# A change to a kernel

A Trainium2 kernel in raw Bass. Each change is traced through the code before it is run; then its result is given, and at the end why.

## The inputs

The reference program's inputs, by name, type and shape:

~~~text
r_user_rep: float32 [512, 512]
r_indices: int32 [512, 50]
L0_rec_item_embeddings: float32 [12500, 512]
L0_rec_W_fuse: float32 [1024, 512]
L0_rec_b_fuse: float32 [512]
L0_rec_W_proj: float32 [512, 12500]
L0_rec_b_proj: float32 [12500]
~~~

## The kernel

This version passes the check below. Parts that the changes do not touch are left out, as marked.

~~~python
from contextlib import ExitStack
import concourse.bass as bass
from concourse import mybir
P = 128
F32 = mybir.dt.float32
F32R = mybir.dt.float32r
I32 = mybir.dt.int32
ALU = mybir.AluOpType
ACT = mybir.ActivationFunctionType
AX_X = mybir.AxisListType.X
TILES = 4
HK = 4
CHUNK = 500
RESIDENT = 7
ROUNDS = 9
UNITS = 7
SLOTS = (11, 11, 17, 17)
LISTING = 2
LISTED = 7
SORTED = 24
RING = 9
USES = tuple(n + (t < LISTING) for t, n in enumerate(SLOTS))
START = tuple(sum(USES[:t]) for t in range(TILES))
HOME_AT = (2, 2, 2, 2)
LAPS_AT = (8, 8, 7, 7)
DVE_FIRST = 7
PE_FIRST = SLOTS[0] - DVE_FIRST
PE_LAST = 0
AHEAD = 5
TURN_EVERY = RESIDENT + 1
HOME_AFTER = (0, 7, 6, 6)
FAR = 1024.0
OUT_SLOTS = 3
BIAS_AT = (4, 5, 6, 7, 0, 2, 3)
LO_ROW = 32
GATE = 7
def retrieval_scores(nc, user_t_in, indices, table, w_fuse, b_fuse, last_item, w_proj, b_proj, out):
    H, B = user_t_in.shape
    K = indices.shape[1] // TILES
    V = table.shape[0]
    CHUNKS = V // CHUNK
    LAST = V - 1
    COLUMNS = SORTED + K
    assert B == TILES * P and H == HK * P and V % CHUNK == 0 and CHUNKS == RESIDENT + 2 * ROUNDS
    assert max(SLOTS) + 2 < SORTED < K and AHEAD + 2 * (RESIDENT - 1) == SLOTS[-1] and SLOTS[0] + 2 + LISTED <= SORTED
    user_dram = user_t_in.rearrange("(k p) n -> k p n", p=P)
    wf_dram = w_fuse.rearrange("(s k p) n -> s p k n", s=2, p=P)
    bp_dram = b_proj.rearrange("(a v) -> a v", a=1)
    out_dram = out.rearrange("(t p) v -> t p v", p=P)
    out_pairs = out.rearrange("(q s p) v -> s p q v", q=2, s=2, p=P)
    with ExitStack() as ctx:
        def sb(name, shape, dt=F32):
            return ctx.enter_context(nc.sbuf_tensor(name, shape, dt))
        def sem(name):
            return ctx.enter_context(nc.semaphore(name))
        w_hi = sb("w_hi", [P, 2 * UNITS, 2, CHUNK], F32R)
        w_lo = sb("w_lo", [P, 2 * UNITS, 2, CHUNK], F32R)
        w_raw = sb("w_raw", [P, 2, HK, CHUNK])
        f_hi = sb("f_hi", [P, TILES, HK, P], F32R)
        f_lo = sb("f_lo", [P, TILES, HK, P], F32R)
        early = sb("early", [P, 2, HK, 512])
        user_t = early[:, 0, :, 0:B]
        wf_user = early[:, 1, :, 0:H]
        bias = early[:, :, :, :].rearrange("p a k n -> p (a k) n")
        raws = [w_raw[:, 0, :, :], w_raw[:, 1, :, :]] + [
            early[:, a, :, :].rearrange("p k n -> p (k n)")[:, 0:HK * CHUNK].rearrange("p (k n) -> p k n", n=CHUNK)
            for a in range(2)]
        out_sb = sb("out_sb", [P, OUT_SLOTS, CHUNK])
        key_left = sb("key_left", [P, 2, K])
        key_sorted = sb("key_sorted", [P, SORTED])
        mask = sb("mask", [P, TILES, SORTED])
        rows = sb("rows", [P, TILES, COLUMNS + 1], I32)
        lap_row = sb("lap_row", [P, TILES], I32)
# ... lines 74 to 77 left out
        laps_i = sb("laps_i", [1, TILES], I32)
        n_left = sb("n_left", [P, TILES])
        extras = sb("extras", [P, LISTING])
        too_many = sb("too_many", [P, LISTING])
# ... lines 82 to 89 left out
        with ExitStack() as first:
            def fb(name, shape, dt=F32):
                return first.enter_context(nc.sbuf_tensor(name, shape, dt))
# ... lines 93 to 96 left out
            total = fb("total", [P, H])
            last_rows = fb("last_rows", [P, H])
            wf_ret = fb("wf_ret", [P, HK, H])
            ret_t = fb("ret_t", [P, HK, P])
# ... lines 101 to 112 left out
        pairs_ps = [ctx.enter_context(nc.psum_tensor(f"pair{i}", [P, 2, 512], F32)) for i in range(4)]
# ... lines 114 to 127 left out
        fused_ps = banks[0:HK]
        total_ps = banks[4]
        wide_ps = banks[5:8]
        first_ps = wide_ps[2]
# ... lines 132 to 139 left out
        wf_ret_landed = sem("wf_ret_landed")
        last_landed = sem("last_landed")
        bf_landed = sem("bf_landed")
        bias_rows_landed = sem("bias_rows_landed")
        bias_hi_ready = sem("bias_hi_ready")
        bias_lo_ready = sem("bias_lo_ready")
        w_landed = [[sem(f"w_landed{e}_{h}") for h in range(2)] for e in range(4)]
        bias_landed = [sem(f"bias_landed{c}") for c in range(RESIDENT)]
# ... lines 148 to 167 left out
        laps_ready = sem("laps_ready")
        n_left_ready = sem("n_left_ready")
        mask_ready = sem("mask_ready")
        kept_ready = sem("kept_ready")
        added = sem("added")
        home_added = sem("home_added")
        last_added = sem("last_added")
        slot_summed = sem("slot_summed")
        late_summed = sem("late_summed")
# ... lines 177 to 208 left out
        def raw_of(c):
            return c % 4
        def raw_uses(c):
            return c // 4 + 1
        def chunk_unit(of, c, k):
            if c == 0:
                return (w0_hi, w0_lo)[of][:, k:k + 2, :]
            return (w_hi, w_lo)[of][:, 2 * (c - 1) + k // 2, :, :]
        def chunk_rows(of, c, k):
            if c == 0:
                return (w0_hi, w0_lo)[of][:, k, :]
            return (w_hi, w_lo)[of][:, 2 * (c - 1) + k // 2, k % 2, :]
        def pair_chunk(i, j):
            return RESIDENT + 2 * i + j
        def pair_raw(i, j):
            return (3 - j) if i % 2 else (1 - j)
        def b_block(i, k, j):
            return raws[pair_raw(i, j)][:, 2 * k:2 * k + 2, :]
        def unit_place(i, u):
            return (2 * (RESIDENT - 1) + UNITS * (i % 2) + u) % (2 * UNITS)
        def unit(of, i, u):
            return (w_hi, w_lo)[of][:, unit_place(i, u), :, :]
        B11, T2, B21, T3, T1, T4, B22 = range(UNITS)
        LAST_GROUP = TILES * RESIDENT - 1
        def unit_source(i, u):
            return {B11: b_block(i, 0, 0), B21: b_block(i, 1, 0), B22: b_block(i, 1, 1), T3: b_block(i, 0, 1),
                    T1: t_sums[:, 0, :, :], T2: t_sums[:, 1, :, :], T4: t_sums[:, 1, :, :]}[u]
        def units_made(i, u):
            return UNITS * i + u + 1
        def pair_loads(i):
            return i // 2 + 1
        def static(t):
            return SLOTS[t] + 1
        def place(t, i):
            return (START[t] + i) % RING
        def slot_uses(t, i):
            return (START[t] + i) // RING + 1
        def last_add(t):
            return SLOTS[t] - 1 - PE_LAST if t == 1 else SLOTS[t] - 1
        def adds_done(t, i):
            return (DVE_FIRST if t else 0) + sum(last_add(u) + 1 for u in range(1, t)) + i + 1
        def turn_bank(t):
            return wide_ps[(TURN_EVERY * t - 1) % 3] if t else first_ps
        def group_bank(t, c):
            if group_of(t, c) == LAST_GROUP:
                return wide_ps[1]
            return wide_ps[(TURN_EVERY * t + c) % 3]
        def group_of(t, c):
            return RESIDENT * t + c
        def wait_copied(engine, g):
            engine.wait_ge(copied, g + 1)
        block = ctx.enter_context(nc.Block())
        @block.sync
        def _(sp):
            def load_chunk(c):
                for h in range(2):
                    if c >= 4:
                        sp.wait_ge(lo_ready, 2 * (c - 4) + h + 1)
                    sp.dma_start(raws[raw_of(c)][:, 2 * h:2 * h + 2, :], w_proj[c, :, 2 * h:2 * h + 2, :])\
                      .then_inc(w_landed[raw_of(c)][h], 16)
            def load_bias(c):
                sp.dma_start(bias[:, BIAS_AT[c]:BIAS_AT[c] + 1, 0:CHUNK],
                             bp_dram[:, c * CHUNK:(c + 1) * CHUNK].unsqueeze(1).to_broadcast([P, 1, CHUNK]))\
                  .then_inc(bias_landed[c], 16)
            def store(t, c):
                g = group_of(t, c)
                wait_copied(sp, g)
                sp.dma_start(out_dram[t, :, c * CHUNK:(c + 1) * CHUNK], out_sb[:, g % OUT_SLOTS, :])\
                  .then_inc(out_stored[g % OUT_SLOTS], 16)
            sp.dma_start(idx[:, 0:K], indices[:, 0:K]).then_inc(first_idx_landed, 16)
            for k in range(HK):
                sp.dma_start(wf_user[:, k, :], wf_dram[0, :, k, :]).then_inc(wf_user_landed[k], 16)
                if k == 0:
                    sp.dma_start(idx[:, K:TILES * K], indices[:, K:TILES * K]).then_inc(idx_landed, 16)
            sp.dma_start(last_rows[:], last_item.to_broadcast([P, H])).then_inc(last_landed, 16)
            load_chunk(0)
            sp.wait_ge(total_zeroed, 1)
# ... lines 286 to 305 left out
            def load_block(i, k, j):
                sp.dma_start(b_block(i, k, j), w_proj[pair_chunk(i, j), :, 2 * k:2 * k + 2, :])\
                  .then_inc(pair_landed[pair_raw(i, j)][k], 16)
            def load_pair(i):
                for j in range(2):
                    for k in range(2):
                        load_block(i, k, j)
            def load_pair_bias(i):
                for j in range(2):
                    c = pair_chunk(i, j)
                    sp.dma_start(pair_bias[i % 2][j].unsqueeze(1),
                                 bp_dram[:, c * CHUNK:(c + 1) * CHUNK].unsqueeze(1).to_broadcast([P, 1, CHUNK]))\
                      .then_inc(pair_bias_landed[i % 2][j], 16)
            def store_pair(i, n):
                e = 4 * i + n
                half, j = ((0, 0), (1, 1), (1, 0), (0, 1))[n]
                c = pair_chunk(i, j)
                sp.wait_ge(pair_evacuated, e + 1)
                sp.dma_start(out_pairs[half, :, :, c * CHUNK:(c + 1) * CHUNK], pair_out[e % OUT_SLOTS])\
                  .then_inc(pair_stored[e % OUT_SLOTS], 16)
# ... lines 326 to 348 left out
            for i in range(ROUNDS):
# ... lines 350 to 352 left out
                if i:
                    store_pair(i - 1, 2)
                    if i + 1 < ROUNDS and i > 0:
                        load_pair_bias(i + 1)
                    store_pair(i - 1, 3)
# ... lines 358 to 370 left out
        def _(pool):
# ... lines 372 to 379 left out
            def gather(to, column, **how):
                return nc.gpsimd.indirect_dma_start(
                    out=to, out_offset=None, in_=table,
                    in_offset=bass.IndirectOffsetOnAxis(ap=column, axis=0), **how)
            def place_free(t, i):
# ... lines 385 to 388 left out
                j = q - START[u]
                if u == 0 and j == SLOTS[0]:
                    pool.wait_ge(ret_turned, 1)
                elif u == 0 and j >= DVE_FIRST:
                    pool.wait_ge(slot_summed, j - DVE_FIRST + 1)
                elif j > last_add(u):
                    pool.wait_ge(late_summed, j - last_add(u))
                else:
                    pool.wait_ge(added, adds_done(u, j))
            def gather_home(t):
                if t:
                    pool.wait_ge(home_added, t)
                gather(home[:], rows[:, t, 0:1]).then_inc(home_landed[t], 16)
            def more_laps(t):
                if t == 0:
                    pool.wait_ge(laps_ready, 1)
                pool.wait_ge(rest_ready, t + 1)
                laps = pool.value_load(laps_i[0:1, t:t + 1], min_val=2, max_val=COLUMNS - SLOTS[t])
                with pool.Fori(1, laps) as lap:
                    pool.wait_ge(lap_row_set[t], lap)
                    pool.wait_ge(home_landed[t], lap * 16)
                    pool.sem_inc(lap_ready, 1)
                    gather(home[:], lap_row[:, t:t + 1], compute_op=ALU.add).then_inc(home_landed[t], 16)
            for t in range(TILES):
                for i in range(USES[t]):
                    if t == 0 and (i == 0 or (i + 1) % 8 == 0):
                        pool.wait_ge(rows_ready, (i + 1) // 8 + 1)
                    elif i == 0:
                        pool.wait_ge(rows_ready, SORTED // 8 + t)
                    if i == HOME_AT[t]:
                        gather_home(t)
                    if i == LAPS_AT[t]:
                        more_laps(t)
                    if i == SLOTS[t]:
                        pool.wait_ge(listed, t + 1)
                    place_free(t, i)
                    skip = {} if t == 0 and i < RING else {"bounds_check": LAST - 1, "oob_is_err": False}
                    gather(ring[:, place(t, i), :], list_row[:, t:t + 1] if i == SLOTS[t] else rows[:, t, i + 1:i + 2],
                           **skip).then_inc(slot_landed[place(t, i)], 16)
        @block.scalar
        def _(act):
            for k in range(HK):
                act.dma_start(user_t[:, k, :], user_dram[k]).then_inc(user_landed[k], 16)
            def split_hi(c, halves=(0, 1)):
                for h in halves:
                    act.wait_ge(w_landed[raw_of(c)][h], 16 * raw_uses(c))
                    nc.scalar.copy(chunk_unit(0, c, 2 * h), raws[raw_of(c)][:, 2 * h:2 * h + 2, :])\
                      .then_inc(hi_ready, 1)
            def keep(i):
                nc.scalar.activation(kept[i], ident[:], ACT.Copy, scale=mask[:, 0, DVE_FIRST + i + 1:DVE_FIRST + i + 2])\
                  .then_inc(kept_ready, 1)
            def mean(t):
                act.wait_ge(ret_turned, t + 1)
                if t:
                    act.wait_ge(fused, HK * t)
                for k in range(HK):
                    nc.scalar.mul(ret_t[:, k, :], turn_bank(t)[:, k * P:(k + 1) * P], 1.0 / K).then_inc(ret_ready, 1)
            def share_last(t):
                act.wait_ge(n_left_ready, 1)
                act.wait_ge(last_landed, 16)
                if t == 1:
                    act.wait_ge(home_added, 1)
                else:
                    act.wait_ge(added, adds_done(t - 1, last_add(t - 1)))
                nc.scalar.activation(total_ps[:], last_rows[:], ACT.Copy, scale=n_left[:, t:t + 1]).then_inc(last_added, 1)
            def fused_hi(t, parts=range(HK)):
                for n in parts:
                    act.wait_ge(fused, HK * t + n + 1)
                    nc.scalar.activation(f_hi[:, t, n, :], fused_ps[n][:, t * P:(t + 1) * P], ACT.Identity,
                                         bias=bf_col[:, n:n + 1]).then_inc(f_hi_ready, 1)
            def keep_last(j):
                act.wait_ge(mask_ready, 2)
                act.wait_ge(fused, HK)
                nc.scalar.activation(ret_t[:, j, :], ident[:], ACT.Copy,
                                     scale=mask[:, 1, last_add(1) + j + 2:last_add(1) + j + 3]).then_inc(kept_ready, 1)
            def copy_out(t, c):
                g = group_of(t, c)
                act.wait_ge(projected, g + 1)
                if g >= OUT_SLOTS:
                    act.wait_ge(out_stored[g % OUT_SLOTS], 16 * (g // OUT_SLOTS))
                nc.scalar.copy(out_sb[:, g % OUT_SLOTS, :], group_bank(t, c)[:, 0:CHUNK]).then_inc(copied, 1)
            def store_first(c):
                act.wait_ge(copied, c + 1)
                act.dma_start(out_dram[0, :, c * CHUNK:(c + 1) * CHUNK], out_sb[:, c % OUT_SLOTS, :])\
                  .then_inc(out_stored[c % OUT_SLOTS], 16)
            def seed(t, c):
                act.wait_ge(bias_landed[c], 16)
                if c == 2:
                    act.wait_ge(ret_ready, HK * (t + 1))
                elif group_of(t, c) == LAST_GROUP:
                    act.wait_ge(copied, LAST_GROUP - 1)
                else:
                    act.wait_ge(copied, group_of(t, c - 3) + 1 if c > 2 else group_of(t - 1, RESIDENT - 2 + c) + 1)
                nc.scalar.copy(group_bank(t, c)[:, 0:CHUNK], bias[:, BIAS_AT[c], 0:CHUNK]).then_inc(seeded, 1)
            act.wait_ge(ident_ready, 1)
            act.wait_ge(mask_ready, 1)
            for i in range(PE_FIRST):
                keep(i)
            nc.scalar.copy(bias_pick, ident[:, 0:RESIDENT]).then_inc(bias_hi_ready, 1)
            act.wait_ge(bias_hi_ready, 1)
            nc.scalar.copy(bias_pick[LO_ROW:LO_ROW + RESIDENT, :],
                           ident[LO_ROW:LO_ROW + RESIDENT, LO_ROW:LO_ROW + RESIDENT]).then_inc(bias_hi_ready, 1)
            act.wait_ge(bias_rows_landed, 32)
            nc.scalar.copy(bias_split, bias_rows).then_inc(bias_hi_ready, 1)
            act.wait_ge(packed, LISTING)
            split_hi(0)
            split_hi(1)
            share_last(1)
            mean(0)
            split_hi(2, (0,))
            act.wait_ge(bf_landed, 16)
            fused_hi(0)
            split_hi(2, (1,))
            split_hi(3)
            for c in range(RESIDENT):
                if c == RESIDENT - 1:
                    share_last(2)
                    mean(1)
                copy_out(0, c)
                if c < PE_LAST:
                    keep_last(c)
                store_first(c)
                if c == 2:
                    split_hi(5)
                elif c in (0, 1):
                    split_hi(4, (c,))
                elif c in (3, 4):
                    split_hi(6, (c - 3,))
            seed(1, 0)
            fused_hi(1, (0, 1))
            seed(1, 1)
            fused_hi(1, (2, 3))
            seed(1, 2)
            for c in range(RESIDENT - 3):
                copy_out(1, c)
                seed(1, c + 3)
            copy_out(1, RESIDENT - 3)
            copy_out(1, RESIDENT - 2)
            seed(2, 0)
            share_last(3)
            mean(2)
            copy_out(1, RESIDENT - 1)
            fused_hi(2, (0, 1))
            seed(2, 1)
# ... lines 533 to 538 left out
            def s_hi_of(q):
                act.wait_ge(s_summed, q + 1)
                nc.scalar.copy(s_hi[:, q, :, :, :].rearrange("p a k n -> p (a k n)"),
                               s_sum[:, :, :].rearrange("p a n -> p (a n)")).then_inc(s_hi_ready, 1)
            def unit_hi_of(i, u):
                if u in (B11, B21):
                    act.wait_ge(pair_landed[pair_raw(i, 0)][u == B21], 16 * pair_loads(i))
                elif u == B22:
                    act.wait_ge(pair_landed[pair_raw(i, 1)][1], 16 * pair_loads(i))
                else:
                    act.wait_ge(t_summed, 4 * i + {T1: 1, T2: 2, T3: 3, T4: 4}[u])
                if i < 2:
                    if unit_place(i, u) < 2 * (RESIDENT - 1):
                        act.wait_ge(projected, group_of(TILES - 1, 1 + unit_place(i, u) // 2) + 1)
                elif u in (B21,):
                    act.wait_ge(c_done, i - 1)
                elif u in (T1, B22):
                    act.wait_ge(b_done, 2 * (i - 2) + (1 if u == T1 else 2))
                else:
                    act.wait_ge(a_done, 4 * (i - 2) + {B11: 1, T2: 2, T3: 3, T4: 4}[u])
                nc.scalar.copy(unit(0, i, u), unit_source(i, u)).then_inc(unit_hi, 1)
            def keep_sum(i, n):
                act.wait_ge(a_done, 4 * i + n + 1)
                if n == 1 and i:
                    act.wait_ge(pair_evacuated, 4 * (i - 1) + 4)
                elif n == 2:
                    act.wait_ge(pair_evacuated, 4 * i + 1)
                elif n == 0 and i:
                    act.wait_ge(pair_evacuated, 4 * (i - 1) + 2)
                nc.scalar.copy(kept_sums[n % 2], a_ps[i % 2][:, :, 0:CHUNK]).then_inc(sum_kept, 1)
            def seed_b(i):
                act.wait_ge(pair_bias_landed[i % 2][1], 16 * (i // 2 + 1))
                if i:
                    act.wait_ge(pair_evacuated, 4 * (i - 1) + 4)
                else:
                    act.wait_ge(f_ready, HK * TILES)
                nc.scalar.copy(b_ps[:, :, 0:CHUNK], pair_bias[i % 2][1].unsqueeze(1).to_broadcast([P, 2, CHUNK]))\
                  .then_inc(b_seeded, 1)
            def seed_c(i):
                act.wait_ge(pair_bias_landed[i % 2][0], 16 * (i // 2 + 1))
                if i:
                    act.wait_ge(pair_evacuated, 4 * (i - 1) + 1)
                else:
                    act.wait_ge(f_ready, HK * TILES)
                nc.scalar.copy(c_ps[:, :, 0:CHUNK], pair_bias[i % 2][0].unsqueeze(1).to_broadcast([P, 2, CHUNK]))\
                  .then_inc(c_seeded, 1)
# ... lines 585 to 642 left out
        def _(dve):
            steps = [0]
            def then(instruction):
                steps[0] += 1
                instruction.then_inc(dve_step, 1)
                dve.wait_ge(dve_step, steps[0])
            def keys(a, b):
                here, raw = key[:, a:b], idx[:, a:b]
                then(nc.vector.tensor_scalar(here, raw, 0.0, float(V), ALU.is_lt, ALU.mult))
                then(nc.vector.scalar_tensor_tensor(here, raw, float(LAST), here, ALU.min, ALU.add))
                then(nc.vector.tensor_scalar(here, here, 0.0, -1.0, ALU.max, ALU.mult))
            def number():
                dve.wait_ge(numbered, 1)
                then(nc.vector.tensor_copy(places, places_i))
                dve.wait_ge(numbered, 2)
                then(nc.vector.tensor_copy(listing[:, :, :, 1].rearrange("p t j -> p (t j)"),
                                           list_row[:, 0:1].to_broadcast([P, LISTING * LISTED])))
                nc.vector.tensor_scalar(ones[:], token, 0.0, None, ALU.is_gt).then_inc(places_ready, 1)
                nc.vector.tensor_scalar(later, places, token, None, ALU.is_gt).then_inc(places_ready, 1)
            def key_of(t):
                return key[:, t * K:(t + 1) * K] if t < LISTING else rows[:, t, SORTED:COLUMNS].bitcast(F32)
            def sort(t):
                src = key_of(t)
                for n in range(SORTED // 8):
                    top = key_sorted[:, 8 * n:8 * n + 8]
                    then(nc.vector.max(top, src))
                    if t == 0:
                        nc.vector.tensor_scalar(rows[:, t, 8 * n:8 * n + 8], top, -1.0, None, ALU.mult)\
                          .then_inc(rows_ready, 1)
                    rest = key_left[:, n % 2, :]
                    then(nc.vector.match_replace(out=rest, in_to_replace=top, in_values=src, imm_value=-float(LAST)))
                    src = rest
                if t:
                    nc.vector.tensor_scalar(rows[:, t, 0:SORTED], key_sorted[:], -1.0, None, ALU.mult)\
                      .then_inc(rows_ready, 1)
                nc.vector.tensor_scalar(mask[:, t, :], key_sorted[:], -float(LAST), None, ALU.is_gt)\
                  .then_inc(mask_ready, 1)
                nc.vector.tensor_scalar(lap_row[:, t:t + 1], key_sorted[:, static(t):static(t) + 1], -1.0, None, ALU.mult)\
                  .then_inc(lap_row_set[t], 1)
                if t < LISTING:
                    then(nc.vector.tensor_scalar(listing[:, t, :, 0], key_sorted[:, static(t) + 1:static(t) + 1 + LISTED],
                                                 float(LAST), None, ALU.add))
                nc.vector.tensor_scalar(rows[:, t, SORTED:COLUMNS], src, -1.0, None, ALU.mult)\
                  .then_inc(rest_ready, 1)
                dve.wait_ge(mask_ready, t + 1)
                dve.wait_ge(rows_ready, SORTED // 8 + t)
                dve.wait_ge(rest_ready, t + 1)
            def count():
                then(nc.vector.tensor_scalar(flags, key[:], -float(LAST), None, ALU.is_gt))
                then(nc.vector.tensor_reduce(n_inner[:], flags.rearrange("p (t k) -> p t k", k=K), AX_X, ALU.add))
                nc.vector.tensor_scalar(extras[:], n_inner[:, 0:LISTING], -float(static(0) + 1), 0.0, ALU.add, ALU.max)\
                  .then_inc(counted, 1)
                then(nc.vector.tensor_copy(rows[:, LISTING:TILES, SORTED:COLUMNS].bitcast(F32),
                                           key[:, LISTING * K:TILES * K].rearrange("p (t k) -> p t k", k=K)))
            def count_columns():
                first, rest = most[:, 0:LISTING], most[:, LISTING:TILES]
                base = static(TILES - 1) + 1
                dve.wait_ge(counts_moved, 1)
                then(nc.vector.tensor_reduce(most[:], first_ps[:, :].rearrange("a (t p) -> a t p", p=P), AX_X, ALU.max))
                nc.vector.tensor_scalar(over[:, 0, LISTING:TILES], rest, base + 0.5, float(SORTED - base),
                                        ALU.is_gt, ALU.mult)
                then(nc.vector.tensor_scalar(over[:, 0, 0:LISTING], first, static(0) + 1 + LISTED + 0.5, None, ALU.is_gt))
                nc.vector.tensor_scalar(over[:, 1, LISTING:TILES], rest, SORTED + 0.5, float(K), ALU.is_gt, ALU.mult)
                then(nc.vector.scalar_tensor_tensor(too_many[:], offset_ps[:, LISTING:2 * LISTING], P + 0.5,
                                                    over[:, 0, 0:LISTING], ALU.is_gt, ALU.max))
                nc.vector.scalar_tensor_tensor(offset[:], too_many[:], FAR, offset_ps[:, 0:LISTING], ALU.mult, ALU.add)
                nc.vector.tensor_scalar(first, too_many[:], float(COLUMNS - static(0) - 1), float(static(0) + 1),
                                        ALU.mult, ALU.add)
                then(nc.vector.scalar_tensor_tensor(rest, over[:, 0, LISTING:TILES], float(base),
                                                    over[:, 1, LISTING:TILES], ALU.add, ALU.add))
                nc.vector.tensor_scalar(laps_i[:, 0:LISTING], most[0:1, 0:LISTING], float(SLOTS[0]), None, ALU.subtract)\
                  .then_inc(laps_ready, 1)
                nc.vector.tensor_scalar(laps_i[:, LISTING:TILES], most[0:1, LISTING:TILES], float(SLOTS[-1]), None,
                                        ALU.subtract).then_inc(laps_ready, 1)
            def count_left():
                then(nc.vector.tensor_tensor(taken[:, 1, :], n_inner[:], most[:], ALU.min))
                then(nc.vector.tensor_scalar(taken[:, 0, :], n_inner[:], 1.0, None, ALU.max))
                for a, b in ((0, LISTING), (LISTING, TILES)):
                    m = nc.vector.scalar_tensor_tensor(taken[:, 1, a:b], taken[:, 1, a:b], float(static(a)),
                                                       taken[:, 0, a:b], ALU.max, ALU.subtract)
                then(m)
                nc.vector.scalar_tensor_tensor(n_left[:], taken[:, 1, :], float(K), most[:], ALU.add, ALU.subtract)\
                  .then_inc(n_left_ready, 1)
                dve.wait_ge(n_left_ready, 1)
                dve.wait_ge(last_landed, 16)
            def list_spots(t):
                then(nc.vector.scalar_tensor_tensor(spot[:, t, :], places[:, 0:LISTED], offset[:, t:t + 1],
                                                    mask[:, t, static(t) + 1:static(t) + 1 + LISTED], ALU.add, ALU.mult))
                nc.vector.tensor_tensor(spots[:, t, :, :], places.unsqueeze(1).to_broadcast([P, LISTED, P]),
                                        spot[:, t, :].unsqueeze(2).to_broadcast([P, LISTED, P]), ALU.is_equal)\
                  .then_inc(spots_ready, 1)
            def list_rows(t):
                dve.wait_ge(packed, t + 1)
                nc.vector.tensor_scalar(list_row[:, t:t + 1], list_ps[:, 2 * t:2 * t + 1], -1.0, float(LAST),
                                        ALU.mult, ALU.add).then_inc(listed, 1)
                then(nc.vector.tensor_copy(list_token[:, t:t + 1], list_ps[:, 2 * t + 1:2 * t + 2]))
            def list_taken(t):
                if t:
                    dve.wait_ge(fused, HK)
                nc.vector.tensor_scalar(ret_t[:, PE_LAST, :] if t else kept[PE_FIRST], places, list_token[:, t:t + 1],
                                        None, ALU.is_equal).then_inc(list_kept, 1)
            def add(t, i):
                here = ring[:, place(t, i), :]
                dve.wait_ge(slot_landed[place(t, i)], 16 * slot_uses(t, i))
                if t == 0 and i == 0:
                    nc.vector.tensor_scalar(total_ps[:], here, mask[:, 0, 1:2], None, ALU.mult).then_inc(added, 1)
                    return
                if i == 0:
                    dve.wait_ge(last_added, t + 1)
                elif t and i == HOME_AFTER[t] + 1:
                    dve.wait_ge(home_added, t + 1)
                else:
                    dve.wait_ge(added, adds_done(t, i - 1))
                if i == last_add(t):
                    dve.wait_ge(ret_turned, t)
                nc.vector.scalar_tensor_tensor(total[:] if i == last_add(t) else total_ps[:], here,
                                               mask[:, t, i + 1:i + 2], total_ps[:], ALU.mult, ALU.add).then_inc(added, 1)
            def add_last():
                dve.wait_ge(added, adds_done(0, DVE_FIRST - 1))
                nc.vector.scalar_tensor_tensor(total_ps[:], last_rows[:], n_left[:, 0:1], total_ps[:], ALU.mult, ALU.add)\
                  .then_inc(last_added, 1)
            def add_home(t):
                if t == 0:
                    dve.wait_ge(padded, 1)
                laps = dve.value_load(laps_i[0:1, t:t + 1], min_val=2, max_val=COLUMNS - SLOTS[t])
                if t == 0:
                    dve.wait_ge(last_added, 1)
                else:
                    dve.wait_ge(added, adds_done(t, HOME_AFTER[t]))
                with dve.Fori(1, laps) as lap:
                    dve.wait_ge(home_landed[t], lap * 16 + 16)
                    nc.vector.tensor_copy(lap_row[:, t:t + 1], rows[:, t, bass.ds(lap + static(t), 1)])\
                      .then_inc(lap_row_set[t], 1)
                dve.wait_ge(home_landed[t], laps * 16)
                nc.vector.tensor_tensor(total_ps[:] if t else total[:], total_ps[:], home[:], ALU.add).then_inc(home_added, 1)
            def split_lo(c, halves=(0, 1)):
                for h in halves:
                    dve.wait_ge(hi_ready, 2 * c + h + 1)
                    raw, hi, lo = raws[raw_of(c)], chunk_unit(0, c, 2 * h), chunk_unit(1, c, 2 * h)
                    for k in range(2):
                        m = nc.vector.tensor_tensor(lo[:, k, :], raw[:, 2 * h + k, :], hi[:, k, :].bitcast(F32),
                                                    ALU.subtract)
                    m.then_inc(lo_ready, 1)
            def bias_lo():
                dve.wait_ge(bias_hi_ready, 3)
                nc.vector.tensor_tensor(bias_split[LO_ROW:LO_ROW + RESIDENT, :], bias_rows[LO_ROW:LO_ROW + RESIDENT, :],
                                        bias_split[LO_ROW:LO_ROW + RESIDENT, :].bitcast(F32), ALU.subtract)\
                  .then_inc(bias_lo_ready, 1)
            def fused_lo(t, parts=range(HK)):
                for n in parts:
                    dve.wait_ge(f_hi_ready, HK * t + n + 1)
                    nc.vector.scalar_tensor_tensor(f_lo[:, t, n, :], fused_ps[n][:, t * P:(t + 1) * P],
                                                   bf_col[:, n:n + 1], f_hi[:, t, n, :].bitcast(F32),
                                                   ALU.add, ALU.subtract).then_inc(f_ready, 1)
            def add_pair(t, i):
                add(t, i)
                add(t, i + 1)
            def f_of(a, k):
                return f_sum[:, a, 2 * k * P:2 * (k + 1) * P]
            def f_total(q):
                dve.wait_ge(f_ready, HK * (2 * q + 2))
                if q == 0:
                    dve.wait_ge(ret_turned, TILES)
                nc.vector.tensor_tensor(f_sum[:, :, :].rearrange("p a n -> p (a n)"),
                                        f_hi[:, 2 * q:2 * q + 2, :, :].rearrange("p t k n -> p (t k n)").bitcast(F32),
                                        f_lo[:, 2 * q:2 * q + 2, :, :].rearrange("p t k n -> p (t k n)").bitcast(F32),
                                        ALU.add).then_inc(f_summed, 1)
            def s_start(q):
                if q:
                    dve.wait_ge(s_lo_ready, q)
                dve.wait_ge(f_summed, q + 1)
                nc.vector.tensor_tensor(s_sum[:, 0, :], f_of(1, 0), f_of(1, 1), ALU.add).then_inc(s_step, 1)
                nc.vector.tensor_tensor(s_sum[:, 2, :], f_of(0, 0), f_of(1, 0), ALU.subtract)
            def s_next(q):
                dve.wait_ge(s_step, 2 * q + 1)
                nc.vector.tensor_tensor(s_sum[:, 1, :], s_sum[:, 0, :], f_of(0, 0), ALU.subtract).then_inc(s_step, 1)
            def s_end(q):
                dve.wait_ge(s_step, 2 * q + 2)
                nc.vector.tensor_tensor(s_sum[:, 3, :], f_of(0, 1), s_sum[:, 1, :], ALU.subtract).then_inc(s_summed, 1)
            def s_lo_of(q):
                dve.wait_ge(s_hi_ready, q + 1)
                nc.vector.tensor_tensor(s_lo[:, q, :, :, :].rearrange("p a k n -> p (a k n)"),
                                        s_sum[:, :, :].rearrange("p a n -> p (a n)"),
                                        s_hi[:, q, :, :, :].rearrange("p a k n -> p (a k n)").bitcast(F32),
                                        ALU.subtract).then_inc(s_lo_ready, 1)
            def t_sum(i, n):
                here, there = [t_sums[:, x, :, :] for x in range(2)]
                if n == 1:
                    dve.wait_ge(pair_landed[pair_raw(i, 0)][0], 16 * pair_loads(i))
                    dve.wait_ge(pair_landed[pair_raw(i, 1)][0], 16 * pair_loads(i))
                    if i:
                        dve.wait_ge(unit_lo, units_made(i - 1, T1))
                    m = nc.vector.tensor_tensor(here, b_block(i, 0, 1), b_block(i, 0, 0), ALU.subtract)
                elif n == 2:
                    dve.wait_ge(pair_landed[pair_raw(i, 1)][1], 16 * pair_loads(i))
                    dve.wait_ge(t_summed, 4 * i + 1)
                    if i:
                        dve.wait_ge(unit_lo, units_made(i - 1, T4))
                    m = nc.vector.tensor_tensor(there, b_block(i, 1, 1), here, ALU.subtract)
                elif n == 3:
                    m = nc.vector.tensor_tensor(b_block(i, 0, 1), b_block(i, 1, 1), b_block(i, 0, 1), ALU.subtract)
                else:
                    dve.wait_ge(pair_landed[pair_raw(i, 0)][1], 16 * pair_loads(i))
                    dve.wait_ge(unit_lo, units_made(i, T2))
                    m = nc.vector.tensor_tensor(there, b_block(i, 1, 0), there, ALU.subtract)
                m.then_inc(t_summed, 1)
            def unit_lo_of(i, u):
                dve.wait_ge(unit_hi, units_made(i, u))
                nc.vector.tensor_tensor(unit(1, i, u), unit_source(i, u), unit(0, i, u).bitcast(F32), ALU.subtract)\
                  .then_inc(unit_lo, 1)
            def evacuate_pair(i, n):
                e = 4 * i + n
                if n == 0:
                    dve.wait_ge(c_done, i + 1)
                    dve.wait_ge(sum_kept, 3 * i + 1)
                    ps, with_it = c_ps, kept_sums[0]
                elif n == 1:
                    dve.wait_ge(b_done, 2 * i + 1)
                    dve.wait_ge(sum_kept, 3 * i + 3)
                    ps, with_it = b_ps, kept_sums[0]
                elif n == 2:
                    dve.wait_ge(a_done, 4 * i + 4)
                    ps, with_it = a_ps[i % 2], pair_bias[i % 2][0].unsqueeze(1).to_broadcast([P, 2, CHUNK])
                else:
                    dve.wait_ge(b_done, 2 * i + 2)
                    ps, with_it = b_ps, kept_sums[1]
                if e >= OUT_SLOTS:
                    dve.wait_ge(pair_stored[e % OUT_SLOTS], 16 * (e // OUT_SLOTS))
                elif e == 2:
                    for s in range(2):
                        dve.wait_ge(out_stored[s], 16 * len(range(s, TILES * RESIDENT, OUT_SLOTS)))
                nc.vector.tensor_tensor(pair_out[e % OUT_SLOTS], ps[:, :, 0:CHUNK], with_it, ALU.add)\
                  .then_inc(pair_evacuated, 1)
            number()
            dve.wait_ge(first_idx_landed, 16)
            keys(0, K)
            sort(0)
            dve.wait_ge(idx_landed, 16)
            keys(K, TILES * K)
            count()
            sort(1)
            sort(2)
            count_columns()
            list_spots(0)
            for i in range(4):
                add(0, i)
            list_rows(0)
            list_taken(0)
            list_spots(1)
            for i in range(4, DVE_FIRST):
                add(0, i)
            bias_lo()
            count_left()
            add_last()
            dve.wait_ge(laps_ready, 2)
            add_home(0)
            split_lo(0)
            list_rows(1)
            split_lo(1)
            fused_lo(0, (0,))
            fused_lo(0, (1,))
            add(1, 0)
            fused_lo(0, (2, 3))
            add(1, 1)
            list_taken(1)
            split_lo(2)
            add(1, 2)
            add(1, 3)
            split_lo(3)
            add(1, 4)
            add(1, 5)
            split_lo(4)
            add(1, 6)
            add(1, 7)
            split_lo(5, (0,))
            add_home(1)
            split_lo(5, (1,))
            split_lo(6, (0,))
            for i in range(8, last_add(1) + 1):
                add(1, i)
            split_lo(6, (1,))
            add_pair(2, 0)
            add(2, 2)
            fused_lo(1, (0, 1))
            add(2, 3)
            fused_lo(1, (2, 3))
            add(2, 4)
            for t in (1, 2):
                for c in range(RESIDENT):
                    if c < RESIDENT - 1:
                        add(t + 1, AHEAD + 2 * c)
                        add(t + 1, AHEAD + 2 * c + 1)
                        if AHEAD + 2 * c + 1 == HOME_AFTER[t + 1]:
                            add_home(t + 1)
                        if t == 1 and c == 1:
                            sort(3)
                    elif t == 1:
                        add_pair(3, 0)
                    else:
                        unit_lo_of(0, B11)
                if t == 1:
# ... lines 944 to 972 left out
            for i in range(ROUNDS):
                more = i + 1 < ROUNDS
                if more and i:
                    t_sum(i + 1, 1)
                    t_sum(i + 1, 2)
# ... lines 978 to 1007 left out
        def _(pe):
            def user_part(k):
                pe.wait_ge(user_landed[k], 16)
                pe.wait_ge(wf_user_landed[k], 16)
                for n in range(HK):
                    m = nc.tensor.matmul(fused_ps[n][:, :], wf_user[:, k, n * P:(n + 1) * P], user_t[:, k, :],
                                         start=(k == 0), stop=(k == HK - 1))
                return m
            def sum_in(rows_in, taken, first=False, last=False, ps=first_ps):
                for k in range(HK):
                    m = nc.tensor.matmul(ps[:, k * P:(k + 1) * P], rows_in[:, k * P:(k + 1) * P], taken,
                                         start=(first and k == 0), stop=last, skip_group_check=True)
                return m
            def turn_slots():
                wait_copied(pe, group_of(0, RESIDENT - 3))
                for j in range(PE_LAST + 1):
                    i = last_add(1) + 1 + j
                    if j < PE_LAST:
                        pe.wait_ge(kept_ready, PE_FIRST + j + 1)
                    else:
                        pe.wait_ge(list_kept, 2)
                    pe.wait_ge(slot_landed[place(1, i)], 16 * slot_uses(1, i))
                    sum_in(ring[:, place(1, i), :], ret_t[:, j, :], first=(j == 0), ps=turn_bank(1)).then_inc(late_summed, 1)
            def turn_sum(t):
                if t == 1:
                    turn_slots()
                    pe.wait_ge(added, adds_done(1, last_add(1)))
                    sum_in(total[:], ident[:], last=True, ps=turn_bank(1)).then_inc(ret_turned, 1)
                    return
                wait_copied(pe, group_of(t - 1, RESIDENT - 3))
                pe.wait_ge(added, adds_done(t, last_add(t)))
                for k in range(HK):
                    m = nc.tensor.transpose(turn_bank(t)[:, k * P:(k + 1) * P], total[:, k * P:(k + 1) * P], ident[:])
                m.then_inc(ret_turned, 1)
            def fuse(t):
                if t == 0:
                    pe.wait_ge(wf_ret_landed, 16)
                for n in range(HK):
                    for k in range(HK):
                        if n == 0:
                            pe.wait_ge(ret_ready, HK * t + k + 1)
                        m = nc.tensor.matmul(fused_ps[n][:, t * P:(t + 1) * P], wf_ret[:, k, n * P:(n + 1) * P],
                                             ret_t[:, k, :], start=False, stop=(k == HK - 1), skip_group_check=True)
                    m.then_inc(fused, 1)
            def project(t, c, ps, first=False, halfway=None, on_bias=False):
                for k in range(HK):
                    if halfway is not None and k == (HK - 1 if halfway == TILES - 1 else HK // 2):
                        turn_sum(halfway)
                    if t == 0 and k % 2 == 0:
                        pe.wait_ge(lo_ready, 2 * c + k // 2 + 1)
                    if first:
                        pe.wait_ge(f_ready, HK * t + k + 1)
                    hi, lo = chunk_rows(0, c, k), chunk_rows(1, c, k)
                    for f, w in ((f_hi, hi), (f_hi, lo), (f_lo, hi)):
                        m = nc.tensor.matmul(ps[:, 0:CHUNK], f[:, t, k, :], w, start=False,
                                             stop=(f is f_lo and k == HK - 1), skip_group_check=on_bias)
                m.then_inc(projected, 1)
            def project_resident(t, c, halfway=None):
                g = group_of(t, c)
                if t:
                    pe.wait_ge(seeded, g - RESIDENT + 1)
                elif g >= 3:
                    wait_copied(pe, g - 3)
                if g == 0:
                    pe.wait_ge(bias_lo_ready, 1)
                    pe.wait_ge(listed, LISTING)
                if t == 0:
# ... lines 1075 to 1078 left out
            def sum_slot(i):
                if i < SLOTS[0]:
                    pe.wait_ge(kept_ready, i - DVE_FIRST + 1)
                else:
                    pe.wait_ge(list_kept, 1)
                pe.wait_ge(slot_landed[place(0, i)], 16 * slot_uses(0, i))
                return sum_in(ring[:, place(0, i), :], kept[i - DVE_FIRST], first=(i == DVE_FIRST), last=(i == SLOTS[0]))
            def pack_list(t):
                pe.wait_ge(spots_ready, t + 1)
                for j in range(LISTED):
                    m = nc.tensor.matmul(list_ps[:, 2 * t:2 * t + 2], spots[:, t, j, :], listing[:, t, j, :],
                                         start=(j == 0), stop=(j == LISTED - 1), skip_group_check=True)
                m.then_inc(packed, 1)
# ... lines 1092 to 1106 left out
            pe.wait_ge(laps_ready, 2)
            for i in range(DVE_FIRST, USES[0]):
                if i == SLOTS[0]:
                    pe.wait_ge(home_added, 1)
                    sum_in(total[:], ident[:])
                m = sum_slot(i)
                m.then_inc(slot_summed if i < SLOTS[0] else ret_turned, 1)
            fuse(0)
            for t in range(TILES):
                for c in range(RESIDENT - (t == TILES - 1)):
                    halfway = t + 1 if c == RESIDENT - 1 else None
                    project_resident(t, c, halfway)
                    if halfway is not None:
                        fuse(halfway)
            def block_product(i, u, ps, rows_of, start=False, stop=False, pairs=range(2)):
                pe.wait_ge(unit_lo, units_made(i, u))
                for q in pairs:
                    for k in range(2):
                        f, f_rest = rows_of(q, k)
                        hi, lo = unit(0, i, u)[:, k, :], unit(1, i, u)[:, k, :]
                        nc.tensor.matmul(ps[:, q, 0:CHUNK], f, hi, start=start and k == 0, stop=False,
                                         skip_group_check=True)
                        nc.tensor.matmul(ps[:, q, 0:CHUNK], f, lo, start=False, stop=False, skip_group_check=True)
                        m = nc.tensor.matmul(ps[:, q, 0:CHUNK], f_rest, hi, start=False, stop=stop and k == 1,
                                             skip_group_check=True)
                return m
            def f_rows(half, k0):
                return lambda q, k: (f_hi[:, 2 * q + half, k0 + k, :], f_lo[:, 2 * q + half, k0 + k, :])
            def s_rows(n):
                return lambda q, k: (s_hi[:, q, n, k, :], s_lo[:, q, n, k, :])
            wait_copied(pe, group_of(TILES - 1, RESIDENT - 4))
            for i in range(ROUNDS):
                a = a_ps[i % 2]
                if i == 1:
                    wait_copied(pe, LAST_GROUP)
                elif i >= 2:
                    pe.wait_ge(pair_evacuated, 4 * (i - 2) + 3)
                block_product(i, B11, a, f_rows(0, 0), start=True).then_inc(a_done, 1)
                if i:
                    pe.wait_ge(pair_evacuated, 4 * (i - 1) + 2)
                    block_product(i - 1, B22, b_ps, s_rows(3), stop=True).then_inc(b_done, 1)
                else:
                    project_resident(TILES - 1, RESIDENT - 1)
                    pe.wait_ge(s_lo_ready, 2)
# ... lines 1151 to 1163 left out
def kernel(**inputs):
# ... lines 1165 to 1182 left out
    for name, a in laid.items():
        arrays[name] = np.ascontiguousarray(a)
        args.append(nc.dram_tensor(name, a.shape, mybir.dt.from_np(a.dtype), kind="ExternalInput").ap())
    shape = (user.shape[0], w_proj.shape[1])
    args.append(nc.dram_tensor("logits", shape, F32, kind="ExternalOutput").ap())
# ... lines 1188 to 1191 left out
~~~

## The check

Each version is built for the chip and then run in the instruction-level simulator with its race detector on. The run must end, and the outputs must be finite and agree with the reference within bounds. A version can fail by a data race, a semaphore race, a deadlock, NaN or inf, wrong values, a read of memory that it has not written, or a refusal by the build. The simulator fills memory that was never written with NaN and refuses most reads of bytes that still belong to an earlier tile.

## Change 1, to the kernel above

~~~diff
--- before.py
+++ after.py
@@ -28,7 +28,7 @@
 PE_LAST = 0
 AHEAD = 5
 TURN_EVERY = RESIDENT + 1
-HOME_AFTER = (0, 7, 6, 6)
+HOME_AFTER = (6, 7, 6, 6)
 FAR = 1024.0
 OUT_SLOTS = 3
 BIAS_AT = (4, 5, 6, 7, 0, 2, 3)
@@ -448,7 +448,7 @@
                 act.wait_ge(last_landed, 16)
                 if t == 1:
                     act.wait_ge(home_added, 1)
-                else:
+                elif t > 1:
                     act.wait_ge(added, adds_done(t - 1, last_add(t - 1)))
                 nc.scalar.activation(total_ps[:], last_rows[:], ACT.Copy, scale=n_left[:, t:t + 1]).then_inc(last_added, 1)
             def fused_hi(t, parts=range(HK)):
@@ -488,6 +488,7 @@
             act.wait_ge(bias_hi_ready, 1)
             nc.scalar.copy(bias_pick[LO_ROW:LO_ROW + RESIDENT, :],
                            ident[LO_ROW:LO_ROW + RESIDENT, LO_ROW:LO_ROW + RESIDENT]).then_inc(bias_hi_ready, 1)
+            share_last(0)
             act.wait_ge(bias_rows_landed, 32)
             nc.scalar.copy(bias_split, bias_rows).then_inc(bias_hi_ready, 1)
             act.wait_ge(packed, LISTING)
@@ -723,8 +724,6 @@
                 then(m)
                 nc.vector.scalar_tensor_tensor(n_left[:], taken[:, 1, :], float(K), most[:], ALU.add, ALU.subtract)\
                   .then_inc(n_left_ready, 1)
-                dve.wait_ge(n_left_ready, 1)
-                dve.wait_ge(last_landed, 16)
             def list_spots(t):
                 then(nc.vector.scalar_tensor_tensor(spot[:, t, :], places[:, 0:LISTED], offset[:, t:t + 1],
                                                     mask[:, t, static(t) + 1:static(t) + 1 + LISTED], ALU.add, ALU.mult))
@@ -744,9 +743,6 @@
             def add(t, i):
                 here = ring[:, place(t, i), :]
                 dve.wait_ge(slot_landed[place(t, i)], 16 * slot_uses(t, i))
-                if t == 0 and i == 0:
-                    nc.vector.tensor_scalar(total_ps[:], here, mask[:, 0, 1:2], None, ALU.mult).then_inc(added, 1)
-                    return
                 if i == 0:
                     dve.wait_ge(last_added, t + 1)
                 elif t and i == HOME_AFTER[t] + 1:
@@ -757,18 +753,13 @@
                     dve.wait_ge(ret_turned, t)
                 nc.vector.scalar_tensor_tensor(total[:] if i == last_add(t) else total_ps[:], here,
                                                mask[:, t, i + 1:i + 2], total_ps[:], ALU.mult, ALU.add).then_inc(added, 1)
-            def add_last():
-                dve.wait_ge(added, adds_done(0, DVE_FIRST - 1))
-                nc.vector.scalar_tensor_tensor(total_ps[:], last_rows[:], n_left[:, 0:1], total_ps[:], ALU.mult, ALU.add)\
-                  .then_inc(last_added, 1)
             def add_home(t):
                 if t == 0:
                     dve.wait_ge(padded, 1)
                 laps = dve.value_load(laps_i[0:1, t:t + 1], min_val=2, max_val=COLUMNS - SLOTS[t])
+                dve.wait_ge(added, adds_done(t, HOME_AFTER[t]))
                 if t == 0:
-                    dve.wait_ge(last_added, 1)
-                else:
-                    dve.wait_ge(added, adds_done(t, HOME_AFTER[t]))
+                    dve.wait_ge(bias_lo_ready, 1)
                 with dve.Fori(1, laps) as lap:
                     dve.wait_ge(home_landed[t], lap * 16 + 16)
                     nc.vector.tensor_copy(lap_row[:, t:t + 1], rows[:, t, bass.ds(lap + static(t), 1)])\
@@ -883,6 +874,7 @@
             sort(1)
             sort(2)
             count_columns()
+            count_left()
             list_spots(0)
             for i in range(4):
                 add(0, i)
@@ -892,8 +884,6 @@
             for i in range(4, DVE_FIRST):
                 add(0, i)
             bias_lo()
-            count_left()
-            add_last()
             dve.wait_ge(laps_ready, 2)
             add_home(0)
             split_lo(0)
~~~

### Trace

1. Hunks in order.
   - `HOME_AFTER[0]` goes from 0 to 6. It is used by `add_home(0)`; in `add` it is guarded by `t and`.
   - `share_last` drops its order wait for t = 0 only, by `elif t > 1`.
   - ScalarE gains `share_last(0)` between the second `bias_pick` copy and the `bias_rows_landed` wait. It writes `total_ps` (`banks[4]`), reads `last_rows` and `n_left[:, 0:1]`, and increments `last_added`.
   - `count_left` loses the waits on `n_left_ready` and `last_landed`.
   - `add(0, 0)` loses its initialising `tensor_scalar` and takes the general path.
   - `add_last` goes.
   - `add_home(0)` waits on `added` and `bias_lo_ready` instead of `last_added`.
   - `count_left()` moves ahead of `list_spots(0)`, and the call to `add_last()` goes.

2. Counts in `added`. `adds_done(0, i)` is 0 + 0 + i + 1. `add(0, 0)` now increments through the last statement of `add`, so one increment per add remains. `add(0, 1)` waits for 1, `add(0, 6)` for 6, and `add_home(0)` for `adds_done(0, 6)` = 7. VectorE issues exactly 4 + 3 adds for tile 0 before it. Tile 1's first add makes 8, and `adds_done(1, 0)` = 7 + 0 + 1 = 8. `last_add(0)` is 10, never reached by i = 0..6, so tile 0's adds write only `total_ps` and no `ret_turned` wait arises. The counts agree.

3. Counts in `last_added`. Formerly VectorE gave 1 and ScalarE gave 2, 3, 4. Now ScalarE gives all four in program order: `share_last(0)`, `(1)`, `(2)`, `(3)`. `add(t, 0)` waits for t + 1, which is 1 for tile 0. The increments for tiles 1 to 3 are each held by `home_added` or `added`, so no other increment can meet the wait for 1.

4. Is there a cycle between ScalarE and VectorE? ScalarE before `share_last(0)` needs `ident_ready`, `mask_ready` 1 (from `sort(0)`) and its own `bias_hi_ready` 1. Then it needs `n_left_ready` 1 and `last_landed` 16. The load of `last_rows` is issued by the sync queue before any wait there. `n_left_ready` comes from `count_left`, now directly after `count_columns` and before `add(0, 0)`. Had `count_left` stayed behind the adds, `add(0, 0)` would wait on itself through ScalarE; the move closes that. `count_columns` waits for `counts_moved`, whose increment is in left-out code. ScalarE's printed instructions before `share_last(0)` include everything it did before that point earlier, so the only steps newly held back are the `bias_split` copy and later ones. Could `counts_moved` need those? `bias_lo` on VectorE, the printed user of `bias_hi_ready` 3, already stood behind `count_columns`. TensorE's printed wait on the result is `bias_lo_ready` in `project_resident` at g = 0, after `fuse(0)`. No printed edge closes a cycle.

5. `bias_lo` runs after `add(0, 6)` and waits for `bias_hi_ready` 3. ScalarE reaches that copy once `share_last(0)` is issued and `bias_rows_landed` is 32. `add_home(0)` then waits for `bias_lo_ready` 1, which VectorE's preceding instruction raises. It is a wait on an already issued producer, so it ends.

6. Pool. For tile 0, slots 0 to 7 are gathered with `rows_ready` waits only, the home gather sits at i = 2, and `more_laps(0)` at i = 8 after slot 7. The lap loop needs VectorE inside `add_home(0)`, which needs adds 0 to 6 and therefore slots 0 to 6, all issued earlier. `place_free` is partly left out; its printed `added` branch still receives the same values. VectorE leaves the loop before `split_lo(0)` as previously, and both engines load `laps_i` after `laps_ready`. No hang there.

7. Who writes `total_ps` before its first read? `add(0, 0)` reads it as an addend. The wait `dve.wait_ge(last_added, t + 1)` with t = 0 demands 1, which is the completion of the activation over all of `total_ps[:]`. No unwritten read follows. The values are the same sum: `last_rows * n_left[:, 0]`, then seven `ring * mask` terms, then `home`. Only the rounding order differs.

8. May ScalarE write bank 4 with no wait for earlier users? The Trainium skill's PSUM page says two engines on one bank and quadrant at once collide, so earlier access matters. The `list_ps` and `offset_ps` placements are left out. `list_ps` cannot lie in bank 4: `list_rows(1)` reads it after all of tile 0's full-width adds to `total_ps`. `offset_ps` is read in `count_columns`; that read precedes the `then` on `rest`, and `n_left_ready` is raised after further `then` waits. A reader of `offset_ps` is therefore finished before ScalarE starts. `fused_ps` is banks 0 to 3 and `wide_ps` 5 to 7. Between `n_left_ready` and `add(0, 0)`, VectorE runs only `list_spots(0)`, with SBUF operands. Later accesses: adds are behind `last_added`, and `share_last(1)` is behind `home_added` 1, after `add_home(0)` has read bank 4.

9. `count_left` at its new place. `n_inner` was made in `count` through `then`. `most` gets `first` by an unwaited instruction and `rest` through `then`; the wait on the later one covers the earlier since the Trainium skill's PSUM page calls the VectorE queue strict FIFO. FIFO issue alone is not visibility, but `dve_step` counts the later instruction's completion, behind the earlier one. The following `laps_i` writes only read `most`. Inside `count_left`, the `taken` writes end in `then` before each read; the pair of sub-ranges reads and writes disjoint columns and `then(m)` ends it. Whether `taken` shares bytes with `spots` or another list buffer is in left-out allocation lines; printed code gives no sign of it.

10. Removed waits. `n_left_ready` and `last_landed` guarded `add_last`, VectorE's only reader of `n_left` and `last_rows`. The surviving reader, `share_last`, waits for both by itself. VectorE still learns of both through `last_added`.

11. The `then` waits in `count_left` also stood between `bias_lo` and `add_home(0)`, and `last_added` with them. `add_home(0)` writes `total[:]`; SP waits on `total_zeroed` before left-out loads, so `bias_rows` may share `total`. In that case `bias_lo` and ScalarE's `bias_split` copy must have finished reading. `bias_lo` waits for `bias_hi_ready` 3, and the new `dve.wait_ge(bias_lo_ready, 1)` covers `bias_lo`. Both readers are ordered ahead of the write. The write to `lap_row` in the loop follows `sort(0)`'s by its `rest_ready` wait.

12. Legality: an activation `Copy` with a `[P, 1]` scale from SBUF to fp32 PSUM is the form used for tiles 1 to 3, and ScalarE may write 4-byte PSUM elements. `add(0, 0)` has one PSUM tensor input, as the VectorE limit requires.

13. Weighing: no fault was found. The riskiest new access is ScalarE's early write of `total_ps`, closed behind by `act.wait_ge(n_left_ready, 1)` and ahead by `dve.wait_ge(last_added, t + 1)`. The remaining doubt is aliasing in left-out allocations around the moved `count_left`. The forecast is that the version passes.

Verdict before the run: it passes the check (chance of passing: 86 in 100).

### Result

The version passed the check.

## Why change 1 passed

A near version failed with a data race:

~~~text
RaceCondition: Single-core race (core 0)
WRITE(total) without proper synchronization with prior op READ(total) which is DVE instruction #78, but this WRITE is only synchronized with DVE instructions through #77.
Prior Instruction I-1396 : DVE TensorTensor wait:S[bias_hi_ready]>=3 out=[dt.float32r@f_lo_set+67072:[[2048, 7], [1, 500]]] in=[dt.float32@total_set+16384:[[512, 7], [1, 500]], dt.float32@f_lo_set+67072:[[2048, 7], [1, 500]]] op=AluOpType.subtract  update:S[bias_lo_ready]++1
[cut]
~~~

From that version to this one:

~~~diff
--- before.py
+++ after.py
@@ -759,4 +759,6 @@
                 laps = dve.value_load(laps_i[0:1, t:t + 1], min_val=2, max_val=COLUMNS - SLOTS[t])
                 dve.wait_ge(added, adds_done(t, HOME_AFTER[t]))
+                if t == 0:
+                    dve.wait_ge(bias_lo_ready, 1)
                 with dve.Fori(1, laps) as lap:
                     dve.wait_ge(home_landed[t], lap * 16 + 16)
~~~

The place most easily broken is `add_home(0)`, whose last `tensor_tensor` writes `total[:]`. The message shows that `bias_lo` reads the same tensor: its input is `total_set+16384`, which is partition 32 (`LO_ROW`) at 512 elements a row, 7 rows of 500.

In the earlier passing kernel, `count_left()` and `add_last()` stood between the two. The `then` waits of the first and `dve.wait_ge(last_added, 1)` counted instructions behind `bias_lo` on VectorE, so its read had ended. Change 1 moves or removes both. `dve.wait_ge(added, adds_done(t, HOME_AFTER[t]))` asks for 7, reached by `add(0, 6)`, which is in front of `bias_lo`. That is the message's "only synchronized with DVE instructions through #77", with `bias_lo` as #78 (#77 is likely `add(0, 6)`).

The near version differs only by lacking `dve.wait_ge(bias_lo_ready, 1)` under `if t == 0`. The message prints `update:S[bias_lo_ready]++1` on the prior read, so that wait orders exactly this pair. ScalarE's read of `bias_rows` is covered too, since `bias_lo` itself waits for `bias_hi_ready` 3.

The deciding rule comes from the message: program order on VectorE does not count as order between a read and a later overlapping write. Whether the near version would harm a chip is not run.

The trace in hindsight. The forecast was right. Step 11 decided it: it inferred that `bias_rows` may share `total`, listed the waits that left with the moved block, and closed the pair with `dve.wait_ge(bias_lo_ready, 1)`. That sharing rested on left-out allocation lines; the message's `total_set+16384` confirms it. Step 13 ranked the `total_ps` write as riskiest, while the near run broke on `total`. Steps 4, 6, 8 and 9 leaned on left-out lines (the `counts_moved` increment, `place_free`, `offset_ps`, the place of `taken`); the pass settles those doubts for the simulator only.

To carry over. When an instruction block is moved or removed on one engine, list which later overlapping write relied on its waits, and check that a remaining wait counts an instruction at or behind the earlier reader, not one in front of it.
